# Filler transposes on the tensor engine during setup and the first batch's attention stages

A Trainium2 kernel in raw Bass, reviewed for correctness before it was run.

## The reference

~~~python
import numpy as np
import jax
import jax.numpy as jnp
def _softmax(x, axis=-1):
    return jax.nn.softmax(x, axis=axis)
def _gelu(x):
    return jax.nn.gelu(x, approximate=True)
def _silu(x):
    return jax.nn.silu(x)
def _sigmoid(x):
    return jax.nn.sigmoid(x)
def _layernorm(x, axis=-1, eps=1e-05):
    m = jnp.mean(x, axis=axis, keepdims=True)
    v = jnp.var(x, axis=axis, keepdims=True)
    return (x - m) / jnp.sqrt(v + eps)
def _scatter_add(tgt, idx, src, axis=0):
    return tgt.at[idx].add(src)
def _segment_sum(src, seg, n):
    return jax.ops.segment_sum(src, seg, n)
kernel_name = 'mk_adaln_d1_jaxref_r8_296332'
def setup_inputs(seed: int=0):
    np.random.seed(seed)
    _w = jnp.asarray
    def _L0_attn_setup():
        import jax, jax.numpy as jnp
        import numpy as np
        import math
        DK = 128
        key = jax.random.key(seed)
        k1, k2 = jax.random.split(key)
        x = jax.random.normal(k1, (4, 256, 128), dtype=jnp.float32)
        W = jax.random.normal(k2, (128, 3 * DK), dtype=jnp.float32) * (1.0 / math.sqrt(128))
        b = jnp.zeros((3 * DK,), dtype=jnp.float32)
        return {'x': x, 'W': W, 'b': b}
    _L0_attn_in = _L0_attn_setup()
    def _L0_ffn_setup():
        import jax, jax.numpy as jnp
        import numpy as np
        B, N, D = (4, 1024, 128)
        HEADS, DH = (8, 64)
        HID = HEADS * DH
        WIN = 128
        NQ, NKV = (128, 256)
        EPS, N_ITERS, FETCH_K = (1.0, 50, 9.0 / 8.0)
        SCALE = DH ** (-0.5)
        def rmsnorm(x, gamma):
            norm = jnp.maximum(jnp.linalg.norm(x, axis=-1, keepdims=True), 1e-12)
            return x / norm * x.shape[-1] ** 0.5 * gamma
        def coor_descent(s, k):
            logk = jnp.log(jnp.asarray(k, s.dtype))
            def body(_, ab):
                a, b = ab
                a = EPS * (logk - jax.nn.logsumexp((s + b) / EPS, axis=-1, keepdims=True))
                b = -jax.nn.relu(s + a)
                return (a, b)
            a, b = jax.lax.fori_loop(0, N_ITERS, body, (jnp.zeros_like(s[..., :1]), -s))
            return jnp.exp((s + a + b) / EPS)
        def route(x, routing_token, num_tokens):
            s = jnp.einsum('bnd,d->bn', x, routing_token)
            k = min(num_tokens * FETCH_K, x.shape[1])
            scores = coor_descent(s, k)
            sel_scores, sel_idx = jax.lax.top_k(scores, num_tokens)
            sel_scores = sel_scores + jax.lax.stop_gradient(1.0 - sel_scores)
            return (sel_scores, sel_idx)
        def light_local_attn(x, gamma, wq, wkv, wo):
            b, n, d = x.shape
            xn = rmsnorm(x, gamma)
            q = xn @ wq
            k, v = jnp.split(xn @ wkv, 2, axis=-1)
            def win(t):
                return t.reshape(b, n // WIN, WIN, HEADS, DH).transpose(0, 1, 3, 2, 4)
            q, k, v = (win(q) * SCALE, win(k), win(v))
            attn = jax.nn.softmax(jnp.einsum('bwhid,bwhjd->bwhij', q, k), axis=-1)
            out = jnp.einsum('bwhij,bwhjd->bwhid', attn, v)
            out = out.transpose(0, 1, 3, 2, 4).reshape(b, n, HID)
            return out @ wo
        def heavy_attn(xq, context, scores_kv, gamma, wq, wkv_t, wo):
            b, nq, d = xq.shape
            nkv = context.shape[1]
            xqn = rmsnorm(xq, gamma)
            ctx = rmsnorm(context, gamma)[:, None]
            q = (xqn @ wq).reshape(b, nq, HEADS, DH).transpose(0, 2, 1, 3) * SCALE
            kvw = wkv_t.reshape(1, HEADS, 2 * DH, d)
            kv = jnp.einsum('rhdi,brni->brhnd', kvw, ctx)
            k, v = jnp.split(kv, 2, axis=-1)
            v = v * scores_kv[:, None, None, :, None]
            k = k.reshape(b, HEADS, nkv, DH)
            v = v.reshape(b, HEADS, nkv, DH)
            attn = jax.nn.softmax(jnp.einsum('bhid,bhjd->bhij', q, k), axis=-1)
            out = jnp.einsum('bhij,bhjd->bhid', attn, v)
            out = out.transpose(0, 2, 1, 3).reshape(b, nq, HID)
            return out @ wo
        key = jax.random.key(seed)
        ks = jax.random.split(key, 10)
        lin = lambda k, shape, fan: jax.random.normal(k, shape, jnp.float32) * fan ** (-0.5)
        return dict(x=jax.random.normal(ks[0], (B, N, D), jnp.float32), gamma_light=jnp.ones((D,), jnp.float32), wq_light=lin(ks[1], (D, HID), D), wkv_light=lin(ks[2], (D, 2 * HID), D), wo_light=lin(ks[3], (HID, D), HID), q_routing_token=jax.random.normal(ks[4], (D,), jnp.float32), kv_routing_token=jax.random.normal(ks[5], (D,), jnp.float32), gamma_heavy=jnp.ones((D,), jnp.float32), wq_heavy=lin(ks[6], (D, HID), D), wkv_heavy=lin(ks[7], (2 * HID, D), D), wo_heavy=lin(ks[8], (HID, D), HID))
    _L0_ffn_in = _L0_ffn_setup()
    _L0_c = _w((lambda *s: np.random.randn(*s).astype(np.float32) * 0.05)(16, 128))
    _L0_wmod = _w((lambda *s: np.random.randn(*s).astype(np.float32) * 0.05)(128, 6 * 128) * 128 ** (-0.5))
    _d = {'L0_attn_x': _L0_attn_in['x'], 'L0_attn_W': _L0_attn_in['W'], 'L0_attn_b': _L0_attn_in['b'], 'L0_ffn_gamma_light': _L0_ffn_in['gamma_light'], 'L0_ffn_wq_light': _L0_ffn_in['wq_light'], 'L0_ffn_wkv_light': _L0_ffn_in['wkv_light'], 'L0_ffn_wo_light': _L0_ffn_in['wo_light'], 'L0_ffn_q_routing_token': _L0_ffn_in['q_routing_token'], 'L0_ffn_kv_routing_token': _L0_ffn_in['kv_routing_token'], 'L0_ffn_gamma_heavy': _L0_ffn_in['gamma_heavy'], 'L0_ffn_wq_heavy': _L0_ffn_in['wq_heavy'], 'L0_ffn_wkv_heavy': _L0_ffn_in['wkv_heavy'], 'L0_ffn_wo_heavy': _L0_ffn_in['wo_heavy'], 'L0_c': _L0_c, 'L0_wmod': _L0_wmod}
    _x0 = _d['L0_attn_x']
    _d['L0_attn_x'] = jax.random.normal(jax.random.fold_in(jax.random.key(seed), 1), (16, 256, 128), dtype=_x0.dtype)
    del _x0
    return _d
def reference(L0_attn_x, L0_attn_W, L0_attn_b, L0_ffn_gamma_light, L0_ffn_wq_light, L0_ffn_wkv_light, L0_ffn_wo_light, L0_ffn_q_routing_token, L0_ffn_kv_routing_token, L0_ffn_gamma_heavy, L0_ffn_wq_heavy, L0_ffn_wkv_heavy, L0_ffn_wo_heavy, L0_c, L0_wmod):
    def _L0_attn_ref(x, W, b):
        import jax, jax.numpy as jnp
        import numpy as np
        import math
        DK = 128
        qkv = jnp.einsum('btc,cd->btd', x, W) + b
        q, k, v = jnp.split(qkv, 3, axis=-1)
        scale = 1.0 / math.sqrt(DK)
        weights = jnp.einsum('btc,bTc->btT', q, k) * scale
        T = weights.shape[-1]
        mask = jnp.tril(jnp.ones((T, T), dtype=jnp.float32))
        logits = jnp.where(mask == 0, jnp.float32(-9000000000000000.0), weights)
        attention = jax.nn.softmax(logits, axis=-1)
        values = jnp.einsum('btT,bTc->btc', attention, v)
        return values
    def _L0_ffn_ref(x, gamma_light, wq_light, wkv_light, wo_light, q_routing_token, kv_routing_token, gamma_heavy, wq_heavy, wkv_heavy, wo_heavy):
        import jax, jax.numpy as jnp
        import numpy as np
        B, N, D = (4, 1024, 128)
        HEADS, DH = (8, 64)
        HID = HEADS * DH
        WIN = 128
        NQ, NKV = (128, 256)
        EPS, N_ITERS, FETCH_K = (1.0, 50, 9.0 / 8.0)
        SCALE = DH ** (-0.5)
        def rmsnorm(x, gamma):
            norm = jnp.maximum(jnp.linalg.norm(x, axis=-1, keepdims=True), 1e-12)
            return x / norm * x.shape[-1] ** 0.5 * gamma
        def coor_descent(s, k):
            logk = jnp.log(jnp.asarray(k, s.dtype))
            def body(_, ab):
                a, b = ab
                a = EPS * (logk - jax.nn.logsumexp((s + b) / EPS, axis=-1, keepdims=True))
                b = -jax.nn.relu(s + a)
                return (a, b)
            a, b = jax.lax.fori_loop(0, N_ITERS, body, (jnp.zeros_like(s[..., :1]), -s))
            return jnp.exp((s + a + b) / EPS)
        def route(x, routing_token, num_tokens):
            s = jnp.einsum('bnd,d->bn', x, routing_token)
            k = min(num_tokens * FETCH_K, x.shape[1])
            scores = coor_descent(s, k)
            sel_scores, sel_idx = jax.lax.top_k(scores, num_tokens)
            sel_scores = sel_scores + jax.lax.stop_gradient(1.0 - sel_scores)
            return (sel_scores, sel_idx)
        def light_local_attn(x, gamma, wq, wkv, wo):
            b, n, d = x.shape
            xn = rmsnorm(x, gamma)
            q = xn @ wq
            k, v = jnp.split(xn @ wkv, 2, axis=-1)
            def win(t):
                return t.reshape(b, n // WIN, WIN, HEADS, DH).transpose(0, 1, 3, 2, 4)
            q, k, v = (win(q) * SCALE, win(k), win(v))
            attn = jax.nn.softmax(jnp.einsum('bwhid,bwhjd->bwhij', q, k), axis=-1)
            out = jnp.einsum('bwhij,bwhjd->bwhid', attn, v)
            out = out.transpose(0, 1, 3, 2, 4).reshape(b, n, HID)
            return out @ wo
        def heavy_attn(xq, context, scores_kv, gamma, wq, wkv_t, wo):
            b, nq, d = xq.shape
            nkv = context.shape[1]
            xqn = rmsnorm(xq, gamma)
            ctx = rmsnorm(context, gamma)[:, None]
            q = (xqn @ wq).reshape(b, nq, HEADS, DH).transpose(0, 2, 1, 3) * SCALE
            kvw = wkv_t.reshape(1, HEADS, 2 * DH, d)
            kv = jnp.einsum('rhdi,brni->brhnd', kvw, ctx)
            k, v = jnp.split(kv, 2, axis=-1)
            v = v * scores_kv[:, None, None, :, None]
            k = k.reshape(b, HEADS, nkv, DH)
            v = v.reshape(b, HEADS, nkv, DH)
            attn = jax.nn.softmax(jnp.einsum('bhid,bhjd->bhij', q, k), axis=-1)
            out = jnp.einsum('bhij,bhjd->bhid', attn, v)
            out = out.transpose(0, 2, 1, 3).reshape(b, nq, HID)
            return out @ wo
        b = x.shape[0]
        light_out = light_local_attn(x, gamma_light, wq_light, wkv_light, wo_light)
        scores_q, idx_q = route(x, q_routing_token, NQ)
        scores_kv, idx_kv = route(x, kv_routing_token, NKV)
        routed_q = jnp.take_along_axis(x, idx_q[..., None], axis=1)
        routed_kv = jnp.take_along_axis(x, idx_kv[..., None], axis=1)
        routed_out = heavy_attn(routed_q, routed_kv, scores_kv, gamma_heavy, wq_heavy, wkv_heavy, wo_heavy)
        routed_out = routed_out * scores_q[..., None]
        heavy_out = jnp.zeros_like(x).at[jnp.arange(b)[:, None], idx_q].set(routed_out)
        return light_out + heavy_out
    x = L0_attn_x
    mod = (_silu(L0_c) @ L0_wmod).reshape(L0_c.shape[0], 6, 1, -1)
    sa, ca, ga, sb, cb, gb = (mod[:, 0], mod[:, 1], mod[:, 2], mod[:, 3], mod[:, 4], mod[:, 5])
    ga = (2 * (ga >= 0) - 1) * jnp.maximum(jnp.abs(ga), 0.25)
    gb = (2 * (gb >= 0) - 1) * jnp.maximum(jnp.abs(gb), 0.25)
    h = _layernorm(x, axis=-1) * (1 + ca) + sa
    x = x + ga * _L0_attn_ref(h, L0_attn_W, L0_attn_b)
    h = _layernorm(x, axis=-1) * (1 + cb) + sb
    x = x + gb * _L0_ffn_ref(h, L0_ffn_gamma_light, L0_ffn_wq_light, L0_ffn_wkv_light, L0_ffn_wo_light, L0_ffn_q_routing_token, L0_ffn_kv_routing_token, L0_ffn_gamma_heavy, L0_ffn_wq_heavy, L0_ffn_wkv_heavy, L0_ffn_wo_heavy)
    return x
_drawn_inputs = setup_inputs
def setup_inputs(seed=0):
    import zlib
    import numpy as np
    out = dict(_drawn_inputs(seed))
    spreads = {'L0_attn_b': (0.0, 0.307),
     'L0_ffn_gamma_light': (1.0, 0.6),
     'L0_ffn_gamma_heavy': (1.0, 0.6)}
    factors = {'L0_ffn_q_routing_token': 2.956, 'L0_ffn_kv_routing_token': 8.0}
    for name, (base, spread) in spreads.items():
        noise = np.random.default_rng([zlib.crc32(name.encode()), seed]).standard_normal(out[name].shape)
        drawn = base * np.exp(spread * noise) if base else spread * noise
        out[name] = jnp.asarray(drawn.astype(out[name].dtype))
    for name, factor in factors.items():
        out[name] = (out[name] * factor).astype(out[name].dtype)
    return out
~~~

## The kernel before

This version passed the check below.

Parts that the change does not touch are left out, as marked.

~~~python
from contextlib import ExitStack
import numpy as np
import concourse.bass as bass
from concourse import mybir
from concourse.alu_op_type import AluOpType as ALU
ACT = mybir.ActivationFunctionType
AX = mybir.AxisListType
F32 = mybir.dt.float32
F32R = mybir.dt.float32r
U32 = mybir.dt.uint32
P = 128
B, N, D = 16, 256, 128
C = N // P
HEADS, DH = 8, 64
HID = HEADS * DH
NQ = 128
K_Q, K_KV = NQ * 9 / 8, float(N)
CD_ITERS = 50
LN_EPS = 1e-5
MASKED = -9.0e15
ATTN_SCALE = float(D) ** -0.5
HEAD_SCALE = float(DH) ** -0.5
PAIRS = B // 2
# ... lines 24 to 27 left out
A_AT = [5 * b // 2 for b in range(B)]
SCORES_AT = A_AT[-1] + 12
H0 = SCORES_AT + 29
L0 = H0 - 4 * B
END = H0 + 4 * B + 16
# ... lines 33 to 44 left out
def adaln_routed_attention(nc, x, w_attn, b_attn, gamma_l, wq_l, wkv_l, wo_l, q_tok, kv_tok,
                           gamma_h, wq_h, wkv_h, wo_h, c, wmod, out):
    with ExitStack() as ctx:
        def sb(name, shape, dt=F32):
            return ctx.enter_context(nc.sbuf_tensor(name, shape, dt))
        def sem(name):
            return ctx.enter_context(nc.semaphore(name))
        ps = [ctx.enter_context(nc.psum_tensor(f"bank{i}", [P, 512], F32)) for i in range(8)]
        xh_dram = nc.dram_tensor("xh_scratch", [B * N, D], F32).ap()
        mod_rows_dram = nc.dram_tensor("mod_rows_scratch", [B, 4, D], F32).ap()
        out_rows = out.rearrange("b n d -> (b n) d")
        X = sb("X", [P, B, C, D])
        XT_hi = sb("XT_hi", [P, B, N], F32R)
        XT_lo = sb("XT_lo", [P, B, N], F32R)
        ident = sb("ident", [P, P])
        first_row = sb("first_row", [2 * B, 1])
        mask = sb("mask", [P, 3 * P])
# ... lines 62 to 82 left out
        R = 2 * B
# ... lines 84 to 120 left out
        QT = [sb(f"QT{i}", [P, 4, N]) for i in two]
        KT = [sb(f"KT{i}", [P, 4, N]) for i in two]
        V = [sb(f"V{i}", [P, C, HID]) for i in two]
# ... lines 124 to 129 left out
        sb = lambda name, shape, dt=F32: early.enter_context(nc.sbuf_tensor(name, shape, dt))
# ... lines 131 to 196 left out
        MOD_FIRST = 4
        ROUNDS = NQ // 8
        HEAVY_PIECES = (4, 6)
        ACT_PT = SCORES_AT - L0 - 6
        SCORE_BANKS = ((0, 7), (2, 3))
        VALUE_BANKS = (6, 4)
        U_FIRST = float(np.float32(np.exp(40.0)))
        SEGMENTS = (0, 17, 33, CD_ITERS - 1)
        ITERATIONS_AT = {SCORES_AT + at: (n, n + count) for at, n, count in (
            (3, 0, 6), (4, 6, 6), (5, 12, 5), (8, 17, 6), (9, 23, 6), (10, 29, 4), (13, 33, 6), (14, 39, 6), (15, 45, 4))}
        LN_AT = [SCORES_AT + at for at in (6, 11, 16)]
        TOP_AT = SCORES_AT + 18
        PACK_AT = TOP_AT + ROUNDS // 2
        A_LAGS = {"s": 4, "x": 13, "h": 2, "qk": 3, "o": 7, "p": 5, "v": 4}
        A_BANKS = {"x": 5, "h": 5, "s": 1, "o": 1, "p": 5, "qk": 1, "v": 5}
        FILL_BANKS = {"x": 6, "h": 5, "s": 2, "o": 3, "p": 4, "qk": 1, "v": 5}
# ... lines 213 to 256 left out
        def _(pool):
            pool.memset(ident[:, :], 0.0).then_inc(g_const, 1)
            pool.memset(mask[:, :], 0.0).then_inc(g_const, 1)
            pool.memset(neg_half[:, :], -0.5).then_inc(g_const, 1)
# ... lines 261 to 265 left out
            pool.wait_ge(g_const, 7)
            pool.affine_select(ident[:, :], ident[:, :], pattern=[[-1, P]], compare_op=ALU.not_equal, fill=1.0,
                               base=0, channel_multiplier=1).then_inc(g_tab, 1)
            pool.affine_select(mask[:, 0:P], mask[:, 0:P], pattern=[[-1, P]], compare_op=ALU.is_ge, fill=MASKED,
# ... lines 270 to 320 left out
                pool.wait_ge(lt["ri"], g + 1)
                q = pr[u][:, :].rearrange("p (h t) -> p h t", h=4)
                pool.tensor_tensor(q, q, rinv[u][:, :, None].broadcast_to([P, 4, P]), ALU.mult)\
                    .then_inc(lt["pn"], 1)
            def add_light(b):
                pool.wait_ge(lt["fin"], b + 1)
                pool.tensor_tensor(X[:, b], X[:, b], tmp[b % 2][:, :, :], ALU.add).then_inc(lt["x"], 1)
            def normalise_h(b, u):
                g = 4 * b + u
                pool.wait_ge(hv["ri"], g + 1)
                q = pr[u][:, :].rearrange("p (h t) -> p h t", h=2)
                pool.tensor_tensor(q, q, rinv[u][:, 0:2, None].broadcast_to([P, 2, N]), ALU.mult)\
                    .then_inc(hv["pn"], 1)
            def gather_rows(b):
                at_least(pool, hv["xqp"], b - 1)
                pool.indirect_dma_start(xg[b % 2][:, :], None, xh_dram, bass.IndirectOffsetOnAxis(rows_at[:, b:b + 1], 0))\
                    .then_inc(hv[f"xg{b % 2}"], 16)
            def gather_first(t):
                if t == H0 - 1:
                    pool.wait_ge(r["selT"], 1)
                    for i in range(2):
                        pool.wait_ge(a[f"xhd{i}"], 8 * B)
                    gather_rows(0)
            def gather(b):
                if b + 1 < B:
                    gather_rows(b + 1)
            def scatter(b):
                pool.wait_ge(hv["fin"], b + 1)
                if b == 0:
                    pool.wait_ge(lt["st"], 16 * B)
                pool.indirect_dma_start(out_rows, bass.IndirectOffsetOnAxis(rows_at[:, b:b + 1], 0), rt[b % 2][:, :], None,
                                        compute_op=ALU.add).then_inc(hv[f"out{b % 2}"], 16)
            run_slots([("L", 5, normalise, 1), ("A", 12, xhat), ("L", 13, add_light), ("A", 8, ln2_rstd),
                       ("T", 0, gather_first), ("H", 9, normalise_h, 3), ("L", 4, normalise, 0), ("A", 11, rms),
                       ("A", 7, residual), ("H", 6, normalise_h, 0), ("H", 6, normalise_h, 1), ("H", 6, normalise_h, 2),
                       ("H", 1, gather), ("L", 6, normalise, 3), ("H", 19, scatter), ("L", 5, normalise, 2),
                       ("A", 9, modulate)])
        @block.scalar
        def _(act):
            act.preload_act_table_set("natural_log_exp_and_others")
            act.dma_start(c_sb[:, :], c).then_inc(c_in, 16)
            act.dma_start(wmod_sb[:, :], wmod).then_inc(wmod_in, 16)
            for j in range(2):
                act.dma_start(b_col[:, j:j + 1], b_attn[j * D:(j + 1) * D].rearrange("(p a) -> p a", a=1)).then_inc(col_in, 16)
            act.wait_ge(c_in, 16)
            act.activation(c_e[:, :], c_sb[:, :], ACT.Exp, scale=-1.0).then_inc(c_exp, 1)
            act.dma_start(gam_col[:, 0:1], gamma_l.rearrange("(p a) -> p a", a=1)).then_inc(gam_in, 16)
            act.dma_start(gam_col[:, 1:2], gamma_h.rearrange("(p a) -> p a", a=1)).then_inc(gam_in, 16)
            act.wait_ge(col_sb, 2)
            rs1_bc = rs1[:, :].rearrange("p (b c) -> p b c", c=C)
            nm1_bc = nm1[:, :].rearrange("p (b c) -> p b c", c=C)
            def ln1(b):
                k = b % 2
                act.wait_ge(nm1_done, 1 if b < 4 else 2)
                at_least(act, a["hp"], b - 1)
                for i in range(C):
                    act.activation(xl[k][:, i, :], X[:, b, i, :], ACT.Identity, bias=nm1_bc[:, b, i:i + 1],
                                   scale=rs1_bc[:, b, i:i + 1]).then_inc(a["xl"], 1)
            def h_evac(b):
                act.wait_ge(a["hp"], b + 1)
                at_least(act, a["vp"], b - 1)
                act.activation(hT[b % 2][:, :], ps[a_bank("h", b)][:, 0:N], ACT.Identity, bias=modT[:, 0, b:b + 1],
                               scale=modT[:, 1, b:b + 1]).then_inc(a["hT"], 1)
            def ln2(b):
                k = b % 2
                act.wait_ge(a["nm"], b + 1)
                at_least(act, a["hm"], b - 1)
                for i in range(C):
                    act.activation(hn[k][:, i, :], X[:, b, i, :], ACT.Identity, bias=nm2[k][:, i:i + 1],
                                   scale=rs2[k][:, i:i + 1]).then_inc(a["hn"], 1)
            def qk_evac(b):
                k = b % 2
                act.wait_ge(a["qkp"], b + 1)
                if b == 0:
                    act.wait_ge(w_small, 1)
                    act.wait_ge(col_in, 32)
                at_least(act, a["Sp"], b - 1)
                act.activation(qT[k][:, :], ps[a_bank("qk", b)][:, 0:N], ACT.Identity, bias=bq_sc[:, :], scale=ATTN_SCALE)\
                    .then_inc(a["qkT"], 1)
                act.activation(kT[k][:, :], ps[a_bank("qk", b)][:, N:2 * N], ACT.Identity, bias=b_col[:, 1:2]).then_inc(a["qkT"], 1)
            def exps_a(b):
                k = b % 2
                act.wait_ge(a["nmx"], b + 1)
                at_least(act, a["PTp"], b - 1)
                at_least(act, a["ri"], b - 1)
                act.activation(sm[k][:, 0:P], sm[k][:, 0:P], ACT.Exp, bias=nmxa[k][:, 0:1],
                               accum_out=suma[k][:, 0:1]).then_inc(a["p"], 1)
                act.activation(sm[k][:, P:3 * P], sm[k][:, P:3 * P], ACT.Exp, bias=nmxa[k][:, 1:2],
                               accum_out=suma[k][:, 1:2]).then_inc(a["p"], 1)
            def pt_evac_a(b):
                act.wait_ge(a["PTp"], b + 1)
                at_least(act, a["Op"], b - 1)
                act.activation(pta[b % 2][:, :], ps[a_bank("p", b)][:, 0:3 * P], ACT.Copy).then_inc(a["PT"], 1)
            def squares(b):
                k = b % 2
                act.wait_ge(a["h2"], b + 1)
                at_least(act, a["ssc"], b - 1)
                at_least(act, a["ss"], 2 * (b - 1))
                for i in range(C):
                    act.activation(hn[k][:, i, :], h2[k][:, i, :], ACT.Square,
                                   accum_out=ss[k][:, i:i + 1]).then_inc(a["ss"], 1)
            def xt_hi(b):
                act.wait_ge(a["xp"], b + 1)
                act.activation(XT_hi[:, b, :], ps[a_bank("x", b)][:, 0:N], ACT.Copy).then_inc(a["xhi"], 1)
            def cd_act(t):
                if t in (SCORES_AT + 3, LN_AT[0] + 1, LN_AT[1] + 1):
                    s = (SCORES_AT + 3, LN_AT[0] + 1, LN_AT[1] + 1).index(t)
                    act.wait_ge(r["t"], s + 1)
                    act.activation(ps[1][0:R, 0:N], cd_t[:, :], ACT.Exp).then_inc(r["e"], 1)
                if t in LN_AT:
                    n = SEGMENTS[LN_AT.index(t) + 1]
                    act.wait_ge(r["u"], n)
                    act.activation(cd_ln[:, :], cd_u[(n - 1) % 2][:, :], ACT.Ln).then_inc(r["ln"], 1)
                if t == LN_AT[2] + 1:
                    act.wait_ge(r["t"], 4)
                    act.activation(score[:, :], cd_t[:, :], ACT.Exp).then_inc(r["sc"], 1)
            def project_evac(b, j):
                act.wait_ge(lt["qkp"], 4 * b + 2 * j + 1)
                at_least(act, lt["Sp"], 2 * (b - 1))
                act.activation((QT, KT)[j][b % 2][:, 0:2, :], ps[0][:, :].rearrange("p (c t) -> p c t", c=2), ACT.Copy)\
                    .then_inc(lt["qka"], 1)
            def q_evac_l(b):
                project_evac(b, 0)
            def k_evac_l(b):
                project_evac(b, 1)
            def v_evac_l(b):
                act.wait_ge(lt["vp"], 2 * b + 1)
                at_least(act, lt["Op"], 2 * (b - 2) + 1)
                act.activation(V[b % 2][:, 0, :], ps[0][:, :], ACT.Copy).then_inc(lt["va"], 1)
            def o_evac(b):
                act.wait_ge(lt["Op"], 2 * b + 1)
                at_least(act, lt["outp"], b)
                act.activation(oT[0][:, :, :], ps[6][:, :].rearrange("p (q t) -> p q t", q=4), ACT.Copy)\
                    .then_inc(lt["oTa"], 1)
            def exps(b, u):
                g = 4 * b + u
                act.wait_ge(lt["mx"], g + 1)
                at_least(act, lt["PTp"], g - 3)
                bank = SCORE_BANKS[u // 2][u % 2]
                for i in range(4):
                    act.activation(pr[u][:, i * P:(i + 1) * P], ps[bank][:, i * P:(i + 1) * P], ACT.Exp,
                                   bias=nmx[u][:, i:i + 1],
                                   accum_out=sums[u][:, i:i + 1]).then_inc(lt["p"], 1)
            def pt_evac_act(b, u):
                g = 4 * b + u
                if g < ACT_PT:
                    return
                act.wait_ge(lt["PTp"], g + 1)
                at_least(act, lt["Op"], g // 2 - 1)
                act.wait_ge(lt["PT"], g)
                act.activation(pt[u][:, :], ps[4][:, :], ACT.Copy).then_inc(lt["PT"], 1)
            def xq_evac(b):
                act.wait_ge(hv["xqp"], b + 1)
                act.activation(xq[b % 2][:, :], ps[1][:, 0:NQ], ACT.Copy).then_inc(hv["xq"], 1)
            def k_evac_h(b):
                act.wait_ge(hv["kp"], 2 * b + 1)
                if b < 2:
                    act.wait_ge(lt["Sp"], 2 * (B - 1 + b))
                at_least(act, hv["Sp"], 2 * (b - 1))
                act.activation(KT[b % 2][:, 0:2, :], ps[7][:, :].rearrange("p (c t) -> p c t", c=2), ACT.Copy)\
                    .then_inc(hv["ka"], 1)
            def q_evac_h(b):
                act.wait_ge(hv["qp"], b + 1)
                if b < 2:
                    act.wait_ge(lt["Sp"], 2 * (B - 1 + b))
                at_least(act, hv["Sp"], 2 * (b - 1))
                act.activation(QT[b % 2][:, :, 0:NQ], ps[0][:, :].rearrange("p (c t) -> p c t", c=4), ACT.Copy)\
                    .then_inc(hv["q"], 1)
            def exps_h(b, u):
                g = 4 * b + u
                act.wait_ge(hv["mx"], g + 1)
                if g < 4:
                    act.wait_ge(lt["PTp"], 4 * B - 3 + g)
                at_least(act, hv["PTp"], g - 3)
                bank = SCORE_BANKS[u // 2][u % 2]
                for i in range(2):
                    act.activation(pr[u][:, i * N:(i + 1) * N], ps[bank][:, i * N:(i + 1) * N], ACT.Exp,
                                   bias=nmx[u][:, i:i + 1],
                                   accum_out=sums[u][:, i:i + 1]).then_inc(hv["p"], 1)
            def pt_evac_h(b, u):
                g = 4 * b + u
                act.wait_ge(hv["PTp"], g + 1)
                if g == 0:
                    act.wait_ge(lt["Op"], 2 * B)
                at_least(act, hv["Op"], b)
                act.activation(pt[u][:, :], ps[4][:, :], ACT.Copy).then_inc(hv["PT"], 1)
            run_slots([("A", 6, pt_evac_a), ("H", 8, pt_evac_h, 3), ("H", 3, k_evac_h), ("L", 7, pt_evac_act, 2),
                       ("A", 5, exps_a), ("T", 0, cd_act), ("H", 6, exps_h, 3), ("L", 6, pt_evac_act, 1),
                       ("A", 2, h_evac), ("L", 5, exps, 2), ("L", 3, k_evac_l), ("H", 5, exps_h, 1), ("L", 2, q_evac_l),
                       ("L", 4, exps, 0), ("H", 6, pt_evac_h, 0), ("A", 13, xt_hi), ("H", 5, exps_h, 2),
                       ("A", 3, qk_evac), ("H", 1, xq_evac), ("L", 7, pt_evac_act, 3), ("L", 4, exps, 1),
                       ("L", 6, exps, 3), ("A", 10, squares), ("L", 5, pt_evac_act, 0), ("A", 1, ln1),
                       ("H", 2, q_evac_h), ("L", 9, o_evac), ("H", 7, pt_evac_h, 2), ("H", 4, exps_h, 0), ("A", 9, ln2),
                       ("H", 6, pt_evac_h, 1), ("L", 4, v_evac_l)])
        @block.tensor
        def _(pe):
            def triple(out, weights, moving, start=True, stop=True):
                pe.matmul(out, weights[1], moving[0], start=start, stop=False)
                pe.matmul(out, weights[0], moving[1], start=False, stop=False)
                return pe.matmul(out, weights[0], moving[0], start=False, stop=stop)
            pe.wait_ge(g_tab, 1)
            pe.wait_ge(c_act, 1)
            pe.transpose(ps[4][:, 0:B], c_s[:, :], ident[0:B, 0:B]).then_inc(cT_ps, 1)
            pe.wait_ge(cT_sb, 1)
            pe.wait_ge(wmod_in, 16)
            for j in range(2):
                mm = pe.matmul(ps[7][:, j * B:(j + 1) * B], wmod_sb[:, j * D:(j + 1) * D], cT[:, :],
                               start=True, stop=True)
            mm.then_inc(col_ps, 1)
            pe.matmul(ps[6][0:B, :], cT[:, :], wmod_sb[:, 2 * D:6 * D], start=True, stop=True).then_inc(row_ps, 1)
            pe.wait_ge(w_at_in, 16)
            def heavy_piece(t):
                if t not in HEAVY_PIECES:
                    return
                n = HEAVY_PIECES.index(t)
                if n == 0:
                    pe.wait_ge(col_sb, 2)
                    pe.wait_ge(wh_in, 80)
                else:
                    pe.wait_ge(w_split, 4)
                for q in range(4):
                    mm = pe.transpose(ps[7][:, q * P:(q + 1) * P], (wk_hT, wv_hT)[n][:, q, :], ident[:, :])
                mm.then_inc(w_ps, 1)
            def h_transpose(b):
                pe.wait_ge(a["xl"], 2 * b + 2)
                at_least(pe, *emptied("h", b))
                for i in range(C):
                    mm = pe.transpose(ps[a_bank("h", b)][:, i * P:(i + 1) * P], xl[b % 2][:, i, :], ident[:, :])
                mm.then_inc(a["hp"], 1)
            def query_key(b):
                pe.wait_ge(a["hT"], b + 1)
                at_least(pe, *emptied("qk", b))
                pe.matmul(ps[a_bank("qk", b)][:, 0:N], w_at[:, 0:D], hT[b % 2][:, :], start=True, stop=True)
                pe.matmul(ps[a_bank("qk", b)][:, N:2 * N], w_at[:, D:2 * D], hT[b % 2][:, :], start=True, stop=True).then_inc(a["qkp"], 1)
            def value_a(b):
                at_least(pe, *emptied("v", b))
                for i in range(C):
                    mm = pe.matmul(ps[a_bank("v", b)][:, i * P:(i + 1) * P], hT[b % 2][:, i * P:(i + 1) * P], w_at[:, 2 * D:3 * D],
                                   start=True, stop=True)
                mm.then_inc(a["vp"], 1)
            def scores_a(b):
                k = b % 2
                pe.wait_ge(a["qkT"], 2 * b + 2)
                at_least(pe, *emptied("s", b))
                pe.matmul(ps[a_bank("s", b)][:, 0:P], qT[k][:, 0:P], kT[k][:, 0:P], start=True, stop=True)
                pe.matmul(ps[a_bank("s", b)][:, P:3 * P], qT[k][:, P:2 * P], kT[k][:, :], start=True, stop=True).then_inc(a["Sp"], 1)
            def p_transpose_a(b):
                pe.wait_ge(a["p"], 2 * b + 2)
                at_least(pe, *emptied("p", b))
                for i in range(3):
                    mm = pe.transpose(ps[a_bank("p", b)][:, i * P:(i + 1) * P], sm[b % 2][:, i * P:(i + 1) * P], ident[:, :])
                mm.then_inc(a["PTp"], 1)
            def values_a(b):
                k = b % 2
                pe.wait_ge(a["PT"], b + 1)
                pe.wait_ge(a["v"], b + 1)
                at_least(pe, *emptied("o", b))
                pe.matmul(ps[a_bank("o", b)][:, 0:P], pta[k][:, 0:P], va[k][:, 0, :], start=True, stop=True)
                pe.matmul(ps[a_bank("o", b)][:, P:2 * P], pta[k][:, P:2 * P], va[k][:, 0, :], start=True, stop=False)
                pe.matmul(ps[a_bank("o", b)][:, P:2 * P], pta[k][:, 2 * P:3 * P], va[k][:, 1, :], start=False, stop=True)\
                    .then_inc(a["Op"], 1)
            def x_transpose(b):
                pe.wait_ge(a["xh"], b + 1)
                if b == 0:
                    pe.wait_ge(row_sb, 1)
                at_least(pe, *emptied("x", b))
                for i in range(C):
                    mm = pe.transpose(ps[a_bank("x", b)][:, i * P:(i + 1) * P], xhs[b % 2][:, i, :], ident[:, :])
                mm.then_inc(a["xp"], 1)
            def selection(t):
                if t == SCORES_AT + 1:
                    pe.wait_ge(r["Sd"], 2)
                    pe.wait_ge(a["ao"], 2 * B)
                    for i in range(C):
                        mm = pe.transpose(ps[1][0:R, i * P:(i + 1) * P], S_dense[:, i, :], ident[:, :])
                    mm.then_inc(r["Sp"], 1)
                if t == PACK_AT:
                    pe.wait_ge(r["w"], 3)
                    for i in range(4):
                        mm = pe.transpose(ps[1][:, i * R:(i + 1) * R], sel[:, i, :], ident[0:R, 0:R])
                    mm.then_inc(r["selp"], 1)
            def project_half(bank, weights, half, b):
                for i in range(2):
                    c = 2 * half + i
                    mm = triple(ps[bank][:, i * N:(i + 1) * N], [w[:, c * P:(c + 1) * P] for w in weights],
                                (XT_hi[:, b, :], XT_lo[:, b, :]))
                return mm
            def project_q_l(b):
                pe.wait_ge(a["xlo"], b + 1)
                if b == 0:
                    pe.wait_ge(w_split, 5)
                at_least(pe, lt["va"], b)
                project_half(0, Q_w, 0, b).then_inc(lt["qkp"], 1)
                at_least(pe, lt["vd"], b)
                project_half(7, Q_w, 1, b).then_inc(lt["qkp"], 1)
            def project_k_l(b):
                pe.wait_ge(lt["qka"], 2 * b + 1)
                project_half(0, K_w, 0, b).then_inc(lt["qkp"], 1)
                pe.wait_ge(lt["qkd"], 2 * b + 1)
                project_half(7, K_w, 1, b).then_inc(lt["qkp"], 1)
            def project_v(b):
                for w in range(C):
                    pe.wait_ge(lt["p"], 16 * b + 4 * w + 4)
                    triple(ps[SCORE_BANKS[0][w]][:, :], [t[:, b, w * P:(w + 1) * P] for t in (XT_hi, XT_lo)],
                           [v[:, :] for v in V_w]).then_inc(lt["vp"], 1)
            def scores(b):
                pe.wait_ge(lt["qka"], 2 * b + 2)
                pe.wait_ge(lt["qkd"], 2 * b + 2)
                for w in range(C):
                    t = slice(w * P, (w + 1) * P)
                    if w == 1:
                        if b == 0:
                            at_least(pe, *filled("s"))
                            at_least(pe, *filled("o"))
                        at_least(pe, lt["p"], 16 * b)
                    for c in range(4):
                        for i in range(2):
                            rows = slice(i * DH, (i + 1) * DH)
                            mm = pe.matmul(ps[SCORE_BANKS[w][i]][:, c * P:(c + 1) * P], QT[b % 2][rows, c, t],
                                           KT[b % 2][rows, c, t], start=True, stop=True)
                    mm.then_inc(lt["Sp"], 1)
            def p_transpose(b, u):
                g = 4 * b + u
                pe.wait_ge(lt["pn"], g + 1)
                if g == 0:
                    at_least(pe, *filled("p"))
                if u == 0:
                    at_least(pe, lt["oTd"], b)
                else:
                    pe.wait_ge(lt["PT"], g)
                for i in range(4):
                    mm = pe.transpose(ps[4][:, i * P:(i + 1) * P], pr[u][:, i * P:(i + 1) * P], ident[:, :])
                mm.then_inc(lt["PTp"], 1)
            def values(b):
                if b == 0:
                    pe.wait_ge(row_sb, 1)
                    at_least(pe, *filled("x"))
                pe.wait_ge(lt["va"], b + 1)
                at_least(pe, lt["fin"], b)
                for w in range(C):
                    pe.wait_ge(lt["PT"], 4 * b + 2 * w + 2)
                    if w == 1:
                        pe.wait_ge(lt["vd"], b + 1)
                    for q in range(4):
                        for i in range(2):
                            h = 2 * q + i
                            mm = pe.matmul(ps[VALUE_BANKS[w]][i * DH:(i + 1) * DH, q * P:(q + 1) * P],
                                           V[b % 2][:, w, h * DH:(h + 1) * DH],
                                           pt[2 * w + i][:, q * P:(q + 1) * P], start=True, stop=True)
                    mm.then_inc(lt["Op"], 1)
            def out_light(b):
                if b == 0:
                    pe.wait_ge(wo_in, 32)
                for w in range(C):
                    pe.wait_ge(lt[("oTa", "oTd")[w]], b + 1)
                    for q in range(4):
                        mm = pe.matmul(ps[6][:, w * D:(w + 1) * D], oT[w][:, q, :], wo_l_sb[:, q, :], start=(q == 0), stop=(q == 3))
                mm.then_inc(lt["outp"], 1)
            def row_transpose(b):
                pe.wait_ge(hv[f"xg{b % 2}"], 16 * (b // 2 + 1))
                if b == 0:
                    pe.wait_ge(r["selT"], 2)
                at_least(pe, hv["xq"], b)
                pe.transpose(ps[1][:, 0:NQ], xg[b % 2][:, :], ident[:, :]).then_inc(hv["xqp"], 1)
            def project_q(b):
                pe.wait_ge(hv["xq"], b + 1)
                if b == 0:
                    pe.wait_ge(lt["va"], B)
                    pe.wait_ge(w_scaled, 1)
                at_least(pe, hv["v"], 2 * b - 1)
                for c in range(4):
                    mm = pe.matmul(ps[0][:, c * NQ:(c + 1) * NQ], QH_w[:, c * P:(c + 1) * P], xq[b % 2][:, :],
                                   start=True, stop=True)
                mm.then_inc(hv["qp"], 1)
            def project_kh_0(b):
                if b == 0:
                    pe.wait_ge(a["xlo"], B)
                    pe.wait_ge(lt["vd"], B)
                at_least(pe, hv["v"], 2 * b)
                project_half(7, KH_w, 0, b).then_inc(hv["kp"], 1)
            def project_kh_1(b):
                pe.wait_ge(hv["q"], b + 1)
                project_half(0, KH_w, 1, b).then_inc(hv["kp"], 1)
            def project_vh(b):
                for w in range(C):
                    pe.wait_ge(hv["p"], 8 * b + 2 * w + 2)
                    triple(ps[SCORE_BANKS[0][w]][:, :], [t[:, b, w * P:(w + 1) * P] for t in (XT_hi, XT_lo)],
                           [v[:, :] for v in VH_w]).then_inc(hv["vp"], 1)
            def scores_h(b):
                pe.wait_ge(hv["q"], b + 1)
                pe.wait_ge(hv["ka"], b + 1)
                pe.wait_ge(hv["kd"], b + 1)
                for n in range(2):
                    if n == 1:
                        if b == 0:
                            pe.wait_ge(lt["p"], 16 * B)
                        at_least(pe, hv["p"], 8 * b)
                    for m in range(2):
                        for i in range(2):
                            rows, c = slice(i * DH, (i + 1) * DH), 2 * n + m
                            mm = pe.matmul(ps[SCORE_BANKS[n][i]][:, m * N:(m + 1) * N], QT[b % 2][rows, c, 0:NQ],
                                           KT[b % 2][rows, c, :], start=True, stop=True)
                    mm.then_inc(hv["Sp"], 1)
            def p_transpose_h(b, u):
                g = 4 * b + u
                pe.wait_ge(hv["pn"], g + 1)
                if g == 0:
                    pe.wait_ge(lt["oTd"], B)
                at_least(pe, hv["PT"], g)
                for i in range(4):
                    mm = pe.transpose(ps[4][:, i * P:(i + 1) * P], pr[u][:, i * P:(i + 1) * P], ident[:, :])
                mm.then_inc(hv["PTp"], 1)
            def values_h(b):
                pe.wait_ge(hv["v"], 2 * b + 2)
                if b == 0:
                    pe.wait_ge(lt["fin"], B)
                at_least(pe, hv["oT"], b)
                for n in range(2):
                    pe.wait_ge(hv["PT"], 4 * b + 2 * n + 2)
                    for m in range(2):
                        for w in range(C):
                            for i in range(2):
                                c = 2 * n + m
                                h = 2 * c + i
                                mm = pe.matmul(ps[6][i * DH:(i + 1) * DH, c * NQ:(c + 1) * NQ],
                                               V[b % 2][:, w, h * DH:(h + 1) * DH],
                                               pt[2 * n + i][:, (2 * m + w) * P:(2 * m + w + 1) * P],
                                               start=(w == 0), stop=(w == C - 1))
                mm.then_inc(hv["Op"], 1)
            def out_heavy(b):
                pe.wait_ge(hv["oT"], b + 1)
                if b == 0:
                    pe.wait_ge(a["xlo"], B)
                at_least(pe, hv["fin"], b)
                for q in range(4):
                    mm = pe.matmul(ps[5][:, 0:D], oT[b % 2][:, q, :], wo_h_sb[:, q, :], start=(q == 0), stop=(q == 3))
                mm.then_inc(hv["outp"], 1)
            run_slots([("H", 12, out_heavy), ("L", 2, project_q_l), ("L", 9, values), ("L", 8, p_transpose, 3),
                       ("A", 6, p_transpose_a), ("L", 4, scores), ("H", 8, p_transpose_h, 3), ("A", 4, scores_a),
                       ("L", 5, project_v), ("T", 0, heavy_piece), ("H", 1, row_transpose), ("H", 7, p_transpose_h, 1),
                       ("L", 7, p_transpose, 2), ("H", 2, project_q), ("L", 5, p_transpose, 0), ("H", 5, project_vh),
                       ("L", 6, p_transpose, 1), ("T", 0, selection), ("H", 3, project_kh_0), ("L", 3, project_k_l),
                       ("A", 2, h_transpose), ("H", 4, scores_h), ("A", 3, query_key), ("H", 8, values_h),
                       ("H", 3, project_kh_1), ("H", 7, p_transpose_h, 2), ("A", 13, x_transpose), ("A", 7, values_a),
                       ("L", 10, out_light), ("H", 5, p_transpose_h, 0), ("A", 4, value_a)])
        @block.vector
        def _(dve):
            def mean_var(st, t, mean, ve, three, six, seven, base=0):
# ... lines 769 to 1094 left out
_INS = ["L0_attn_x", "L0_attn_W", "L0_attn_b", "L0_ffn_gamma_light", "L0_ffn_wq_light", "L0_ffn_wkv_light",
        "L0_ffn_wo_light", "L0_ffn_q_routing_token", "L0_ffn_kv_routing_token", "L0_ffn_gamma_heavy",
        "L0_ffn_wq_heavy", "L0_ffn_wkv_heavy", "L0_ffn_wo_heavy", "L0_c", "L0_wmod"]
def kernel(**inputs):
# ... lines 1099 to 1104 left out
    for name in _INS:
        arr = _np.ascontiguousarray(inputs[name])
        arrays[f"in_{name}"] = arr
        args.append(nc.dram_tensor(f"in_{name}", arr.shape, _mybir.dt.from_np(arr.dtype), kind="ExternalInput").ap())
    out = nc.dram_tensor("out", (B, N, D), F32, kind="ExternalOutput").ap()
# ... lines 1110 to 1113 left out
~~~

## The change

The tensor engine's clock drops to half rate when it idles, and the start of the kernel has many short waits on DMA, the scalar engine and the vector engine. A helper, `keep_busy(n)`, issues `n` identity transposes into PSUM bank 1, whose contents are discarded. It is called ahead of the setup waits and ahead of the batch-0 waits in the transpose, query/key, score and probability-transpose stages. The aim is that the array is already warm when the real work arrives, with no change to the results.

~~~diff
--- before.py
+++ after.py
@@ -517,11 +517,16 @@
             def triple(out, weights, moving, start=True, stop=True):
                 pe.matmul(out, weights[1], moving[0], start=start, stop=False)
                 pe.matmul(out, weights[0], moving[1], start=False, stop=False)
                 return pe.matmul(out, weights[0], moving[0], start=False, stop=stop)
+            def keep_busy(n):
+                for _ in range(n):
+                    pe.transpose(ps[1][:, 0:P], ident[:, :], ident[:, :])
             pe.wait_ge(g_tab, 1)
+            keep_busy(15)
             pe.wait_ge(c_act, 1)
             pe.transpose(ps[4][:, 0:B], c_s[:, :], ident[0:B, 0:B]).then_inc(cT_ps, 1)
+            keep_busy(6)
             pe.wait_ge(cT_sb, 1)
             pe.wait_ge(wmod_in, 16)
             for j in range(2):
                 mm = pe.matmul(ps[7][:, j * B:(j + 1) * B], wmod_sb[:, j * D:(j + 1) * D], cT[:, :],
@@ -541,14 +546,18 @@
                 for q in range(4):
                     mm = pe.transpose(ps[7][:, q * P:(q + 1) * P], (wk_hT, wv_hT)[n][:, q, :], ident[:, :])
                 mm.then_inc(w_ps, 1)
             def h_transpose(b):
+                if b == 0:
+                    keep_busy(8)
                 pe.wait_ge(a["xl"], 2 * b + 2)
                 at_least(pe, *emptied("h", b))
                 for i in range(C):
                     mm = pe.transpose(ps[a_bank("h", b)][:, i * P:(i + 1) * P], xl[b % 2][:, i, :], ident[:, :])
                 mm.then_inc(a["hp"], 1)
             def query_key(b):
+                if b == 0:
+                    keep_busy(5)
                 pe.wait_ge(a["hT"], b + 1)
                 at_least(pe, *emptied("qk", b))
                 pe.matmul(ps[a_bank("qk", b)][:, 0:N], w_at[:, 0:D], hT[b % 2][:, :], start=True, stop=True)
                 pe.matmul(ps[a_bank("qk", b)][:, N:2 * N], w_at[:, D:2 * D], hT[b % 2][:, :], start=True, stop=True).then_inc(a["qkp"], 1)
@@ -559,13 +568,17 @@
                                    start=True, stop=True)
                 mm.then_inc(a["vp"], 1)
             def scores_a(b):
                 k = b % 2
+                if b == 0:
+                    keep_busy(12)
                 pe.wait_ge(a["qkT"], 2 * b + 2)
                 at_least(pe, *emptied("s", b))
                 pe.matmul(ps[a_bank("s", b)][:, 0:P], qT[k][:, 0:P], kT[k][:, 0:P], start=True, stop=True)
                 pe.matmul(ps[a_bank("s", b)][:, P:3 * P], qT[k][:, P:2 * P], kT[k][:, :], start=True, stop=True).then_inc(a["Sp"], 1)
             def p_transpose_a(b):
+                if b == 0:
+                    keep_busy(20)
                 pe.wait_ge(a["p"], 2 * b + 2)
                 at_least(pe, *emptied("p", b))
                 for i in range(3):
                     mm = pe.transpose(ps[a_bank("p", b)][:, i * P:(i + 1) * P], sm[b % 2][:, i * P:(i + 1) * P], ident[:, :])
~~~

## The check

The check is the build for the chip, then a run in the instruction-level simulator with its race detector on. The run must end, and the outputs must be finite and agree with the reference within bounds. The ways it can end:

A. it passes
B. a data race: two accesses to the same memory (SBUF, PSUM or DRAM) that nothing orders, a PSUM bank conflict among them
C. a semaphore race: a wait that different increments can meet, or an increment or clear that is not ordered with a wait and can change what the wait sees
D. deadlock or hang: instructions wait on each other for ever, whether the build finds the cycle, the simulator stops, or the run times out
E. NaN or inf turns up in an output or on the way
F. wrong values: finite, but they differ from the reference by more than the check allows
G. a read of memory that was never written or still holds another tile's data, or an access out of bounds
H. the build refuses the kernel: no space, an operand or instruction that the hardware rules do not allow, or a check of the builder such as low-precision accumulation
I. the chip stops the program with an error

## The review, before the run

The change adds only PE instructions. Each one reads `ident` and writes `ps[1][:, 0:P]`. It adds no semaphore increments and no waits, so every existing count stands. The risk lies in who else holds bank 1 when each filler group runs.

**Owners of bank 1.** Both `A_BANKS` and `FILL_BANKS` give `"qk": 1`. So `a_bank("qk", b)` is bank 1 for batches 0 and 1, whichever map the omitted selector picks. `query_key(b)` writes columns 0:N and N:2N. `qk_evac(b)` on the scalar engine reads both halves after `act.wait_ge(a["qkp"], b + 1)`, and signals completion with two increments of `a["qkT"]`.

**Setup groups, 15 and 6.** They follow `pe.wait_ge(g_tab, 1)`, the same guard the existing `c_s` transpose uses for `ident`. The visible setup matmuls use banks 4, 7 and 6. Nothing visible reads bank 1 yet, and PE writes to it are in order. Safe.

**`h_transpose(0)`, 8, and `query_key(0)`, 5.** These run at slots 2 and 3, before batch 0's Q and K are written. `query_key(0)` then overwrites the bank with `start=True`. Safe.

**`scores_a(0)`, 12. This is the place to trust least.**
- `A_AT[0] = 0`, so `query_key(0)` is at slot 3 and `scores_a(0)` at slot 4.
- In the PE list, `("A", 4, scores_a)` comes before `("A", 2, h_transpose)`, `("T", 0, heavy_piece)` and `("A", 4, value_a)`. No other A stage falls between `query_key(0)` and it.
- The PE stream is therefore: the second QK matmul, which increments `qkp`; twelve transposes into `ps[1][:, 0:P]`; then `pe.wait_ge(a["qkT"], 2 * b + 2)`.
- That wait is the only thing that tells PE the evacuation is finished, and the fillers stand in front of it.
- Meanwhile ACT is released by `qkp` and reads `ps[a_bank("qk", b)][:, 0:N]`. Columns 0:128 of that range are the ones being overwritten.
- ACT may start later still, because for `b == 0` it also waits for `w_small` and `col_in`.
- Nothing orders the PE write after the ACT read. They overlap in bytes and in the same bank and quadrants. The Trainium skill's PSUM page describes a PE write against a ScalarE access to one bank and quadrant as a collision.

**`p_transpose_a(0)`, 20.** The same fault recurs one batch later. `A_AT[1] = 5 // 2 = 2`, so `query_key(1)` is at slot 5. `p_transpose_a(0)` is at slot 6, and it precedes `scores_a(1)` in the list. PE has seen `qkT >= 2` for batch 0, but not the `qkT >= 4` that would cover batch 1. Its fillers overwrite batch 1's Q while `qk_evac(1)` may be reading it. The later `pe.wait_ge(a["p"], 2 * b + 2)` concerns batch 0 and comes after the fillers.

**If the race went unreported.** Columns 0:128 of Q^T in the bank would hold the identity, so `qT` for the first 128 tokens would be wrong or mixed. The outputs would be finite but wrong, since softmax stays finite. The race detector should report the unordered pair before the comparison.

**Other checks.**
- Operands: both are fp32 128×128 and the output is 128 columns in one bank, so the build has no visible reason to refuse it.
- Initialisation: `ident` is complete at `g_tab >= 1`, so there is no unwritten read.
- Accumulation: no accumulation group is open in bank 1 when the fillers run, because the QK matmuls use `start=True, stop=True`.
- Deadlock: the fillers wait on nothing, and all existing waits keep their order.
- Semaphores: no counts changed.

A repair would put the fillers in a bank with no live contents at those slots, or place these two groups after a wait for the matching `qkT`.

Chances: A 3%, B 91%, C 1%, D 1%, E 0.5%, F 2%, G 0.5%, H 0.5%, I 0.5%.

Forecast: B.

## The result

The version failed with a data race.

~~~text
PsumBankConflict: PSUM bank conflict (core 0): Activation READ(bank1) and the earlier PE WRITE(bank1) both use PSUM bank 1, partitions 0-31, and nothing orders them: the earlier instruction is PE instruction #54 and engine Activation is only synchronized with PE instructions through #42. Two engines may not access one 2048-byte PSUM bank within the same 32-partition quadrant at the same time, reads included and whether or not their bytes overlap (here partitions 0-127 on PE and 0-127 on Activation): the bank is one single-ported RAM per partition and the hardware does not arbitrate. On trn2 the NEFF runs to completion and NRT reports TRAINIUM_NC_ERROR_TYPE_PSUM_COLLISION (NRT_EXEC_COMPLETED_WITH_ERR, code 1004), a colliding read can return corrupted data and a colliding Activation or DVE write is mostly dropped; measured for every pairing of a PE write, an Activation read or write and a DVE read or write in one block, clean across quadrants and across banks. Order the two with a semaphore wait, or put them on different banks. (neuron-cc's scheduler fences such pairs, in a pass concourse does not run; Tile serializes the accesses to each PSUM bank.)
Prior Instruction I-2706 :  PE Matmult out=[dt.float32@bank1_set:[[512, 128], [1, 128]]] in=[dt.float32@ident_set:[[128, 128], [1, 128]], dt.float32@ident_set:[[128, 128], [1, 128]]] start_tensor_calc=True stop_tensor_calc=True is_transpose=True tile_size=(128, 128) tile_position=(0, 0) 
Current Instruction I-896 : ACT Activation wait:S[col_in]>=32 out=[dt.float32@qT0_set:[[256, 128], [1, 256]]] in=[dt.float32@bank1_set:[[512, 128], [1, 256]], dt.float32@bq_sc_set:[[1, 128], [1, 1]], 0.08838834764831845, 0] func=ActivationFunctionType.Identity  update:S[a_qkT]++1
~~~

## The repair

A later version passed the same check. Against the failing version:

~~~diff
--- before.py
+++ after.py
@@ -514,19 +514,19 @@
                        ("H", 6, pt_evac_h, 1), ("L", 4, v_evac_l)])
         @block.tensor
         def _(pe):
             def triple(out, weights, moving, start=True, stop=True):
                 pe.matmul(out, weights[1], moving[0], start=start, stop=False)
                 pe.matmul(out, weights[0], moving[1], start=False, stop=False)
                 return pe.matmul(out, weights[0], moving[0], start=False, stop=stop)
             def keep_busy(n):
                 for _ in range(n):
-                    pe.transpose(ps[1][:, 0:P], ident[:, :], ident[:, :])
+                    pe.transpose(ps[0][:, 0:P], ident[:, :], ident[:, :])
             pe.wait_ge(g_tab, 1)
             keep_busy(15)
             pe.wait_ge(c_act, 1)
             pe.transpose(ps[4][:, 0:B], c_s[:, :], ident[0:B, 0:B]).then_inc(cT_ps, 1)
             keep_busy(6)
             pe.wait_ge(cT_sb, 1)
             pe.wait_ge(wmod_in, 16)
             for j in range(2):
                 mm = pe.matmul(ps[7][:, j * B:(j + 1) * B], wmod_sb[:, j * D:(j + 1) * D], cT[:, :],
~~~

## Why

**The fault.** `keep_busy` writes `ps[1][:, 0:P]`. Both bank tables give `"qk": 1`, so bank 1 also holds the Q and K projections of batch 0. In `scores_a(0)` the new `keep_busy(12)` stands in front of `pe.wait_ge(a["qkT"], 2 * b + 2)`. That wait is the line by which PE learns that the scalar engine has emptied the bank.

**Order of events.** The PE instructions can be counted from the code, leaving out the semaphore waits and taking the slots in the order the lags imply:

- 15 fillers, #1 to #15
- the `c_s` transpose, #16
- 6 fillers, #17 to #22
- two column matmuls and one row matmul, #23 to #25
- 8 fillers and two transposes in `h_transpose(0)`, #26 to #35
- 5 fillers and two matmuls in `query_key(0)`, #36 to #42
- 12 fillers in `scores_a(0)`, #43 to #54

The message names the same two numbers. Activation is synchronised with PE "only" through #42, which is the second QK matmul, the one carrying `.then_inc(a["qkp"], 1)`. The conflicting write is #54, the last of the twelve fillers.

The reader is identified by its operands: output `qT0`, bias `bq_sc`, scale 0.0883 (`ATTN_SCALE`), and a wait on `col_in` of 32. It is the first activation of `qk_evac(0)`, which reads columns 0:N. After `qkp` reaches 1, PE runs on into its fillers while ACT waits for `w_small` and `col_in` and then reads. No line orders these two.

The overlap is in bytes as well as in the bank. Columns 0:128 held Q and now receive the identity. The message calls the PE write the earlier access, so in the simulated order the fillers preceded the read. If so, the first half of `qT` would have been built from the identity; the run stopped at the conflict, so no output shows this.

**The other groups.** The setup groups and those in `h_transpose(0)` and `query_key(0)` come before the QK matmuls on PE, which overwrite them with `start=True`. They lose nothing. The 20 fillers in `p_transpose_a(0)` have the same shape of fault: `query_key(1)` falls at slot 5 (`A_AT[1]` = 2, lag 3), these fillers at slot 6, and the wait for `qkT` of 4 comes later in `scores_a(1)`. The run stopped at the first conflict, so this second one was not run on its own.

**The repair.** One line changes: `ps[1]` becomes `ps[0]` inside `keep_busy`. Bank 0 is in neither `A_BANKS` nor `FILL_BANKS`, and setup uses 4, 6 and 7. Its first visible user is `project_q_l(0)`. With `SCORES_AT` = 37 + 12 = 49, `H0` = 78 and `L0` = 14, that stage falls at about slot 16. The last fillers are at slot 6. `project_half` then overwrites the bank in PE order, and `project_evac` reads it only after `lt["qkp"]`, incremented after that write.

So the fillers share their bank with no visible reader while they run. This is a cure: the data that was being overwritten is no longer touched. It covers all six groups at once.

**Not settled.** `run_slots`, `a_bank`, `emptied` and the vector engine's code are left out. That nothing there uses bank 0 early is supported by the pass, not by lines shown. Whether the fillers save time is not shown.

## On a chip

Yes, if the two accesses overlap in time: the Trainium skill's PSUM page says a PE write meeting a ScalarE read on one bank and quadrant is not arbitrated, mostly gives the reader wrong data and ends the run with status 1004. By the code, even without a collision in time, fillers that finish before the read leave the identity where Q should be, so `qT` for the first 128 tokens is wrong. No chip run is shown.

## The review in hindsight

The forecast was right, and the deciding step was placing the fillers between two lines of the PE stream: "That wait is the only thing that tells PE the evacuation is finished, and the fillers stand in front of it." The tool's numbers, #42 and #54, are the ends it described: the matmul that increments `qkp` and the last of the twelve fillers. The remark that ACT is delayed for batch 0 by `w_small` and `col_in` also fits, since the reported reader carries the `col_in` wait.

One real gap lies in "Owners of bank 1". It lists only `"qk"`, but `A_BANKS` also puts `"s"` and `"o"` on bank 1. For the group in `p_transpose_a(0)`, the scores were a further possible tenant if the selector chose that map. That does not affect the reported conflict.

"The same fault recurs one batch later" was stated as fact; the slot arithmetic supports it, but the run stopped before reaching it.

## What to carry to other kernels

Work whose result is thrown away still owns the memory it writes. When filler instructions are added, list every stage that holds the target PSUM bank at each place they run, and follow the engine's stream from the last real write of that bank to the wait that shows it was read. A filler placed before that wait races with the reader, even though it adds no semaphore and its own output does not matter. Here a bank with no visible tenant until a later phase, first overwritten by the same engine with `start=True`, removed the problem for every group at once; in another kernel, check every engine's use of the chosen bank while the fillers run, and that the first real write there starts afresh and is waited for by its readers.
